# A change to a kernel

A Trainium2 kernel in raw Bass. Each change is traced through the code before it is run; then its result is given, and at the end why.

## The inputs

From the reference program:

~~~python
kernel_name = 'mk_audio_tower_d2_tok_audfeat512_r4_ba1c73'
~~~

The reference program's inputs, by name, type and shape:

~~~text
x: float32 [32, 750, 64]
L0_tok_W: float32 [1024, 128]
L0_tok_b: float32 [128]
L0_tok_gamma: float32 [128]
L0_tok_beta: float32 [128]
L0_attn_A_log: float32 [128, 16]
L0_attn_ln_gamma: float32 [128]
L0_attn_ln_beta: float32 [128]
L0_attn_delta_W: float32 [128, 1]
L0_attn_delta_b: float32 [1]
L0_attn_B_W: float32 [128, 2048]
L0_attn_B_b: float32 [2048]
L0_attn_C_W: float32 [128, 2048]
L0_attn_C_b: float32 [2048]
L0_attn_D_W: float32 [128, 128]
L0_attn_D_b: float32 [128]
L0_attn_D_scale: float32 [128]
L0_attn_key_W: float32 [128, 64]
L0_attn_key_b: float32 [64]
L0_attn_recall_W: float32 [64, 128]
L0_attn_recall_b: float32 [128]
L0_attn_gate_W: float32 [128, 1]
L0_attn_gate_b: float32 [1]
L0_attn_M: float32 [64, 64]
L0_ffn_w_gating: float32 [128, 6]
L0_ffn_gamma: float32 [128]
L0_ffn_w1: float32 [6, 128, 512]
L0_ffn_w2: float32 [6, 512, 128]
L1_attn_qkv_w: float32 [384, 128]
L1_attn_qkv_b: float32 [384]
L1_attn_rpb: float32 [16, 13]
L1_attn_proj_w: float32 [128, 128]
L1_attn_proj_b: float32 [128]
L1_ffn_router_w: float32 [11, 128]
L1_ffn_W1: float32 [6, 128, 341]
L1_ffn_b1: float32 [6, 341]
L1_ffn_W2: float32 [6, 341, 128]
L1_ffn_b2: float32 [6, 128]
~~~

## The kernel

This version passes the check below. Parts that the changes do not touch are left out, as marked.

~~~python
import math
from contextlib import ExitStack
import concourse.bass as bass
from concourse import mybir
def audio_tower(nc, t, out):
    f32 = mybir.dt.float32
    f32r = mybir.dt.float32r
    ALU = mybir.AluOpType
    ACT = mybir.ActivationFunctionType
    AX = mybir.AxisListType.X
    B, L, D = out.shape
    CB = 4
    NCH = B // CB
    NP = NCH // 2
    CT = CB * L
    TOK = B * L
    G = L + 1
    NS = 16
    NE = 6
    HID = 512
    HT = HID // D
# ... lines 22 to 28 left out
    LG0 = 400
    TS = 128
    NTILE = (TOK + NE * (TS - 1)) // TS
    NTILE += NTILE % 2
    NTHR = -(-TOK // TS)
    SCALE = float(D // HEADS) ** -0.5
    EPS = 1e-5
# ... lines 36 to 45 left out
    with ctx:
        def sb(name, shape, dt=f32):
            return ctx.enter_context(nc.sbuf_tensor("s_" + name, shape, dt))
        def sem(name):
            return ctx.enter_context(nc.semaphore(name))
        xfm = sb("xfm", [128, TOK])
        xnfm = sb("xnfm", [128, TOK])
        H = sb("H", [L, B, D])
        cols = sb("cols", [128, NCOL])
        rows = sb("rows", [128, 4, D])
        ident = sb("ident", [128, 128])
# ... lines 57 to 63 left out
        stat = sb("stat", [L, 2, CB, 6])
        mv = sb("mv", [L, 2, CB, 2])
        rstd = sb("rstd", [L, 2, CB])
        rstd2 = sb("rstd2", [L, 2, CB])
        pa = sb("pa", [L, 2, CB])
        mhalf = sb("mhalf", [L, CB])
        xs = sb("xs", [L, 2, CB, D])
# ... lines 71 to 74 left out
        A_neg = sb("A_neg", [128, NS])
        A_c = sb("A_c", [128, NS])
        gate = sb("gate", [L, B])
        slot = sb("slot", [L, B], mybir.dt.uint32)
# ... lines 79 to 86 stand in the diff
        def take(*shape, parts=128):
            n = 1
            for s in shape:
                n *= s
            view = R[0:parts, taken[0]:taken[0] + n]
            taken[0] += n
            assert taken[0] <= R_COLS
            if len(shape) > 1:
                ax = "abcd"[:len(shape)]
                view = view.rearrange("p (" + " ".join(ax) + ") -> p " + " ".join(ax),
                                      **{x: s for x, s in zip(ax, shape)})
            return view
        def bank(b, parts=128, n=CT):
# ... lines 100 to 111 left out
        def wait_apart(eng, s, value):
            eng.wait_ge(s, value)
            eng.sem_inc(apart, 1)
        class Tally:
            def __init__(self, eng, s):
                self.eng, self.sem, self.base, self.n = eng, s, 0, 0
            def add(self, ins):
                self.n += 1
                return ins.then_inc(self.sem, 1)
            def wait(self, apart=False):
                (wait_apart(self.eng, self.sem, self.base + self.n) if apart
                 else self.eng.wait_ge(self.sem, self.base + self.n))
            def loop(self, trips, per):
                start = self.base + self.n
                with self.eng.Fori(0, trips) as i:
                    self.base, self.n = start + i * per, 0
                    yield i
                    assert self.n == per, (self.n, per)
                self.base, self.n = start + trips * per, 0
        def stage_end(eng, k):
            eng.drain().then_inc(stage_done, 1)
            eng.wait_ge(stage_done, 4 * k)
        def fm(tile, c):
            return tile[:, bass.ds(c * CT, CT)]
        def seqs(tile, c):
            return tile[:, bass.ds(c * CB, CB), :]
        def col(name, k=0):
            return cols[:, at[name] + k:at[name] + k + 1]
        class Norm:
            def __init__(self, tag, n):
                self.n = n
                self.var_ready = sem(tag + "_var_ready")
                self.rstd_ready = sem(tag + "_rstd_ready")
                self.xs_ready = sem(tag + "_xs_ready")
# ... lines 146 to 151 stand in the diff
            step.wait(True)
            for j in range(CB):
                ins = dve.bn_aggr(mv[:, u, j, :], stat[:, u, j, :])
            ins.then_inc(nm.var_ready, 1)
        def norm_pool(pool, nm, step, u, c, ready, two):
            step.add(pool.tensor_scalar(pa[:, u, :], mv[:, u, :, 1], 1.0, EPS, ALU.mult, ALU.add))
            step.wait()
            last = pool.tensor_tensor(rstd[:, u, :], pa[:, u, :], mhalf[:, :], ALU.pow)
            if two:
                step.add(last)
                step.wait()
                step.add(pool.tensor_tensor(pa[:, u, :], rstd[:, u, :], rstd[:, u, :], ALU.mult))
                step.wait()
                step.add(pool.tensor_tensor(pa[:, u, :], pa[:, u, :], mv[:, u, :, 1], ALU.mult))
                step.wait(True)
                step.add(pool.tensor_scalar(pa[:, u, :], pa[:, u, :], 1.0, EPS, ALU.mult, ALU.add))
                step.wait()
# ... lines 169 to 181 stand in the diff
            if keep is None:
                wait_apart(act, nm.xT_ready, nm.n * (c + 1))
            for j in range(CB):
# ... lines 185 to 191 stand in the diff
                if w:
                    pe.wait_ge(nm.xs1_ready, c + 3)
                else:
                    pe.wait_ge(nm.xs_ready, c + 1)
                pe.wait_ge(nm.xT_free, nm.n * c + w + 1)
# ... lines 197 to 199 left out
                ins.then_inc(nm.xT_ready, 1)
        def norm_copies(act, nm, u, c, banks, scale=None, bias=None, dst=xfm, hi=None):
            for w in range(nm.n):
                wait_apart(act, nm.xT_ready, 2 * nm.n + nm.n * c + w + 1)
# ... lines 204 to 211 left out
                ins.then_inc(nm.xT_free, 1)
        fresh()
        w_emb = take(4, 2, D)
        xg = take(2, 4, CB * G)
# ... lines 216 to 223 stand in the diff
        mv0 = take(2, CB, 2, parts=L)
        rstd0 = take(2, CB, parts=L)
# ... lines 226 to 238 left out
        NPAIR = NS // 2
# ... lines 240 to 264 left out
        lg = take(B, NE, parts=L)
        nC = Norm("c", 1)
        hm_mm = sem("hm_mm")
        sig_ready = sem("sig_ready")
        hm_free = sem("hm_free")
        cF_ready = sem("cF_ready")
# ... lines 271 to 278 stand in the diff
        r3 = take(B, parts=L)
# ... lines 280 to 308 stand in the diff
        xt_ready = [sem("xt_ready0"), sem("xt_ready1")]
        xT_mm = sem("xT_mm")
# ... lines 311 to 315 left out
        o_mm = sem("o_mm")
        ot_ready = sem("ot_ready")
# ... lines 318 to 323 stand in the diff
        W_AT = R_COLS - B * D - W_COLS
        taken[0] = W_AT
# ... lines 326 to 392 left out
        def _(sp):
            sp.dma_start(w_emb, t["w_emb"]).then_inc(w_emb_ready, 16)
            for u in range(2):
                sp.dma_start(xg[:, u], t["xg"][u]).then_inc(xg_ready[u], 16)
            sp.dma_start(cols[:, :], t["cols"]).then_inc(cols_ready, 16)
            sp.dma_start(ident[:, :], t["ident"]).then_inc(wload, 16)
            sp.dma_start(rows[:, :, :], t["rows"]).then_inc(wload, 16)
            sp.dma_start(wprep[:, 0:3, :], t["w_full"]).then_inc(wload, 16)
            sp.dma_start(wprep[0:64, 3, :], t["key_WT"]).then_inc(wload, 16)
            sp.dma_start(wprep[0:64, 4, 0:64], t["M_T"]).then_inc(wload, 16)
            sp.dma_start(wprep[0:64, 5, :], t["recall_W"]).then_inc(wload, 16)
            sp.dma_start(keyb[:, :], t["key_b"]).then_inc(wload, 16)
            sp.dma_start(smallw[:, 0:NE + NPART], t["smallw"]).then_inc(wload, 16)
            sp.dma_start(prio[:, :], t["prio"]).then_inc(wload, 16)
            with sp.Fori(1, NP) as i:
                for u in range(2):
# ... lines 409 to 434 stand in the diff
                    sp.dma_start(out[bass.ds((i * 2 + u) * CB, CB)].rearrange("b l d -> l b d"), fo[:, u])\
                        .then_inc(out_done[u], 16)
            for u in range(2):
                sp.wait_ge(out_done[u], 16 * (NP + 1))
        @block.gpsimd
        def _(pool):
# ... lines 441 to 449 stand in the diff
                    wait_apart(pool, nA0[0], i * 2 + u + 1)
                    step.add(pool.tensor_scalar(pa[:, u, :], mv0[:, u, :, 1], 1.0, EPS, ALU.mult, ALU.add))
                    step.wait()
                    pool.tensor_tensor(rstd0[:, u, :], pa[:, u, :], mhalf[:, :], ALU.pow).then_inc(nA0[1], 1)
            def rstd_stream(i):
                for u in range(2):
                    wait_apart(pool, nA.var_ready, i * 2 + u + 1)
# ... lines 457 to 466 left out
            for i in step.loop(NP - 1, step.n - before_0):
                rstd_embed(i + 1)
# ... lines 469 to 475 stand in the diff
            def add_state(n, u):
                wait_apart(pool, prod_ready, n + 1)
                pool.dma_start(Y[:, :], bufC[:, u], accum_op=ALU.add, max_dma_last_dim=TOK // 2 * 4)\
                    .then_inc(Y_added, 16)
                pool.wait_ge(Y_added, 16 * n + 16)
            with pool.Fori(0, NPAIR - 1) as i:
# ... lines 482 to 510 stand in the diff
            def add_experts(f, lo, hi, first_wait=None):
                for layer, e, j in FFN[lo:hi]:
                    if (layer, j) == (2, FT - 1):
# ... lines 514 to 518 left out
                        a3, t3 = (x.rearrange("p (j l) -> p j l", j=CB) for x in (facc, ftmp[:, e % 2]))
                        other = bb.rearrange("p (j o) -> p j o", o=1).to_broadcast([D, CB, L]) if e == 0 else a3
# ... lines 521 to 527 stand in the diff
                    pool.tensor_tensor(z[:, 1, 0:NPART], euler, z[:, 0, 0:NPART], ALU.pow).then_inc(rt_exp, 1)
                if att:
# ... lines 530 to 537 stand in the diff
                    add_experts(f, 0, 17, c - 1 if out else None)
                if att:
                    for o in range(1, K):
                        wait_apart(pool, pb_free, c * K + o + 1)
                        pool.tensor_tensor(pv[:, u], pv[:, u], pv_t[:, o % 2], ALU.add).then_inc(pv_add, 1)
                        if o < K - 1:
                            wait_apart(pool, pv_add, c * (K - 1) + o)
                    if ffn:
                        add_experts(f, 17, 27)
                    wait_apart(pool, nF.var_ready, c + 1)
# ... lines 548 to 561 stand in the diff
            pool_chunk(NCH - 2, 0)
            pool_chunk(NCH - 1, 1, nxt=False)
            pool_chunk(NCH, 0, att=False)
            stage_end(pool, 5)
        @block.scalar
        def _(act):
            act.wait_ge(cols_ready, 16)
            act.activation(A_pos[:, :], cols[:, at["A_log"]:at["A_log"] + NS], ACT.Exp).then_inc(prep_act, 1)
            act.sem_inc(y_fm_ready, 2)
            act.sem_inc(nA.xT_free, 2)
            def load_table(func, k):
                act.activation(unused[:, k:k + 1], ident[:, 0:1], func)
# ... lines 574 to 584 left out
            act.sem_inc(nA.xs1_ready, 2)
# ... lines 586 to 620 left out
            def silus(i, first=False):
                for u in range(2):
                    n = i * 2 + u
                    act.wait_ge(B_free, n + 1)
                    for h in range(NH):
                        wait_apart(act, bc_mm, n * 2 * NH + h + 1)
                        act.activation(group(bufB, u, h), psum[:, h * HB:(h + 1) * HB, 0:CT], ACT.Silu,
                                       bias=cols[:, bass.ds(n + at["B_b"], 1)], scale=1.0,
# ... lines 629 to 631 left out
                    for h in range(NH):
                        wait_apart(act, bc_mm, n * 2 * NH + NH + h + 1)
                        act.activation(group(bufC, u, h), psum[:, h * HB:(h + 1) * HB, 0:CT], ACT.Silu,
                                       bias=cols[:, bass.ds(n + at["C_b"], 1)], scale=1.0).then_inc(bc_free, 1)
# ... lines 636 to 647 left out
            act.sem_inc(nC.xT_free, 2)
            def gates(i):
                for u in range(2):
                    act.wait_ge(hm_mm, i * 2 + u + 1)
                    act.wait_ge(hm_free, i * 2 + u + 1)
                    act.activation(sig[:, u], bank(2 + u), ACT.Sigmoid, bias=col("gate_b"), scale=1.0)\
# ... lines 654 to 660 stand in the diff
            act.sem_inc(nC.xs1_ready, 2)
            gates(0)
            gates(1)
            with act.Fori(1, NP - 1) as i:
                gates(i + 1)
# ... lines 666 to 674 stand in the diff
                act.wait_ge(hT_mm, t + 1)
                act.wait_ge(h_mm, t + 3)
                act.activation(hid[:, u], psum[:, 2 + u, 0:HID], ACT.Gelu).then_inc(hid_ready, 1)
            def rows_out(t, u, stored=None):
                if stored is not None:
                    act.wait_ge(ot_stored[u], stored)
                act.wait_ge(o_mm, t + 3)
                act.activation(ot[:, u], psum[:, 6 + u, 0:D], ACT.Copy).then_inc(ot_ready, 1)
# ... lines 683 to 694 left out
            act.sem_inc(nE.xT_free, 2)
# ... lines 696 to 698 left out
            act.sem_inc(nF.xT_free, 2)
            act.sem_inc(f_free, 2)
            def gelus(f, lo, hi):
                for layer, e, j in FFN[lo:hi]:
                    if layer == 1:
# ... lines 704 to 707 left out
                        act.activation(fh[0:kk, e % 3, j], bank(j % 2 if e % 2 == 0 else (j + 1) % 2, kk), ACT.Gelu,
                                       bias=col("b1", 2 * e + j) if j < 2 else b1b[:, e:e + 1], scale=1.0)\
                            .then_inc(f_free, 1)
            def act_chunk(c, u, att=True, ffn=True, nxt=True):
                f = c - 1
                if att:
                    for k, b in enumerate((6, 7, 3)):
                        act.wait_ge(qkv_mm, c * 3 + k + 1)
                        act.activation(qkv[:, u, k], bank(b), ACT.Identity,
                                       bias=qb if k == 0 else col("qkv_b", k),
                                       scale=SCALE if k == 0 else 1.0).then_inc(qkv_ready, 1)
# ... lines 719 to 752 left out
        def _(dve):
# ... lines 754 to 816 left out
            before_1 = step.n
# ... lines 818 to 900 left out
            dve.sem_inc(hm_free, 2)
            dve.sem_inc(cT_free, 2)
            dve.sem_inc(lg_free, 2)
            def memory_read(i):
                for u in range(2):
                    c = i * 2 + u
                    dve.wait_ge(sig_ready, c + 1)
                    dve.wait_ge(cT_ready, c + 1)
                    step.add(dve.scalar_tensor_tensor(cF[:, u], bank(u), mem_b[:, 0:1], sig[:, u], ALU.add, ALU.mult))
                    step.wait()
                    dve.sem_inc(hm_free, 1)
                    dve.tensor_tensor(cF[:, u], cF[:, u], fm(Y, c), ALU.add).then_inc(cF_ready, 1)
            def onto_stream(i):
                for u in range(2):
                    c = i * 2 + u
                    dve.wait_ge(cT_ready, c + 3)
# ... lines 917 to 967 stand in the diff
            step.wait()
            tt(r1, r1, r4, ALU.mult)
            tt(r3, r3, r4, ALU.mult)
            tt(r3, r3, r1, ALU.add)
            step.add(dve.tensor_scalar(r3, r3, 1e-9, None, ALU.add))
            step.wait()
# ... lines 974 to 1013 stand in the diff
                dve.wait_ge(hT_mm, t + 3)
                dve.tensor_copy(hidT[:, u].rearrange("p j t -> p (j t)"), psum[:, 4 + u, 0:HID]).then_inc(hidT_ready, 1)
# ... lines 1016 to 1021 left out
            hidden_copy(NTILE - 2, 0)
# ... lines 1023 to 1029 stand in the diff
                step.add(dve.tensor_tensor(seqs(H, c), seqs(H, c), seqs(OG, c), ALU.add))
                step.wait(True)
                norm_stats(dve, nE, step, seqs(H, c), u)
            def normed_e(c, u):
                dve.wait_ge(nE.rstd_ready, c + 1)
                norm_apply(dve, nE, u, c)
            dve.sem_inc(fo_free, 2)
            dve.sem_inc(facc_add, 2)
            for u in range(2):
                dve.sem_inc(out_done[u], 16)
# ... lines 1040 to 1185 left out
            before_1 = step.n
# ... lines 1187 to 1196 left out
        def _(pe):
# ... lines 1198 to 1220 left out
            def to_fm(nm, i, banks):
                for u in range(2):
                    norm_transposes(pe, nm, u, i * 2 + u, banks)
# ... lines 1224 to 1279 left out
            pe.sem_inc(cT_ready, 2)
            pe.sem_inc(nC.xT_ready, 2)
            def read_memory(i):
                for u in range(2):
                    c = i * 2 + u
                    pe.wait_ge(hm_free, c + 1)
                    pe.matmul(bank(u), w_mem[:, :], fm(Y, c), start=True, stop=True)
                    pe.matmul(bank(2 + u), wprep[:, 2, :], fm(Y, c), start=True, stop=True).then_inc(hm_mm, 1)
            def memory_tm(i):
                for u in range(2):
                    c = i * 2 + u
                    pe.wait_ge(cF_ready, c + 1)
                    pe.wait_ge(cT_free, c + 1)
                    for j in range(CB):
                        ins = pe.transpose(bank_tm(4 + u)[:, j, :], cF[:, u, j * L:(j + 1) * L], ident[:, :])
                    ins.then_inc(cT_ready, 1)
            def logits(i):
                for u in range(2):
                    c = i * 2 + u
                    pe.wait_ge(nC.xT_free, 2 + c + 1)
                    pe.wait_ge(lg_free, c + 1)
                    for j in range(CB):
                        ins = pe.matmul(psum[0:L, 6 + u, LG0 + j * NE:LG0 + (j + 1) * NE],
                                        lgx[:, u, j * L:(j + 1) * L], smallw[:, 0:NE], start=True, stop=True)
                    ins.then_inc(lg_mm, 1)
            pe.sem_inc(lg_mm, 2)
# ... lines 1306 to 1328 stand in the diff
                if keep:
                    pe.reg_mov(e_old[u], e_new[u])
                pe.reg_load(e_new[u], tile_e[0:1, bass.ds(t, 1)])
# ... lines 1332 to 1343 left out
            def layer2(t, u, e):
                pe.wait_ge(hidT_ready, t + 1)
                pe.wait_ge(ot_ready, t + 1)
                for j in range(HT):
# ... lines 1348 to 1354 stand in the diff
                layer1(t, u, expert(e_new[u]))
                if more:
# ... lines 1357 to 1378 left out
            pe.sem_inc(nE.xT_ready, 2)
# ... lines 1380 to 1383 left out
            def ffn(f, lo, hi):
# ... lines 1385 to 1495 left out
def kernel(**inp):
# ... lines 1497 to 1500 left out
    B, S, C = a["x"].shape
    L = (S - 16) // 8 + 1
    G, D, CB, NS, NE, K, HEADS = L + 1, 128, 4, 16, 6, 7, 16
    f = np.float32
    def c_(x):
        return np.ascontiguousarray(x)
# ... lines 1507 to 1529 left out
    t["smallw"] = c_(np.concatenate([a["L0_ffn_w_gating"], a["L1_ffn_router_w"].T], axis=1))
    t["prio"] = c_(np.broadcast_to(np.arange(16, 0, -1).astype(f)[None], (128, 16)))
# ... lines 1532 to 1541 stand in the diff
    cw = a["L0_attn_C_W"].reshape(D, D, NS).transpose(2, 0, 1)
    t["wBC"] = c_(np.stack([bw, cw], axis=2).reshape(NS // 2, 2, D, 2, D).transpose(0, 2, 1, 3, 4))
    t["w1"] = c_(a["L0_ffn_w1"].transpose(1, 0, 2))
# ... lines 1545 to 1563 left out
    parts = [(6,), (5, 1), (4, 2), (4, 1, 1), (3, 3), (3, 2, 1), (3, 1, 1, 1), (2, 2, 2), (2, 2, 1, 1),
             (2, 1, 1, 1, 1), (1, 1, 1, 1, 1, 1)]
# ... lines 1566 to 1578 left out
~~~

## The check

Each version is built for the chip and then run in the instruction-level simulator with its race detector on. The run must end, and the outputs must be finite and agree with the reference within bounds. A version can fail by a data race, a semaphore race, a deadlock, NaN or inf, wrong values, a read of memory that it has not written, or a refusal by the build. The simulator fills memory that was never written with NaN and refuses most reads of bytes that still belong to an earlier tile.

## Change 1, to the kernel above

~~~diff
--- before.py
+++ after.py
@@ -79,8 +79,12 @@
         R_COLS = 10 * TOK + 1
         R = sb("R", [128, R_COLS])
         psum = ctx.enter_context(nc.psum_tensor("psum", [128, 8, 512], f32))
-        x_sorted = nc.dram_tensor("x_sorted", (NTILE * TS, D), f32, kind="Internal").ap()
-        y_sorted = nc.dram_tensor("y_sorted", (NTILE * TS, D), f32, kind="Internal").ap()
+        XD = D + 4
+        RX = TOK + TS
+        EMPTY = NE // 2 * RX
+        XROWS = EMPTY + TS
+        x_sorted = nc.dram_tensor("x_sorted", (XROWS, XD), f32, kind="Internal").ap()
+        y_rows = nc.dram_tensor("y_rows", (TOK + XROWS, D), f32, kind="Internal").ap()
         taken = [0]
         def fresh():
             taken[0] = 0
@@ -146,6 +150,7 @@
                 self.xs1_ready = sem(tag + "_xs1_ready")
                 self.xT_ready = sem(tag + "_xT_ready")
                 self.xT_free = sem(tag + "_xT_free")
+                self.rstd, self.rstd2 = rstd, rstd2
         def norm_stats(dve, nm, step, src, u):
             for j in range(CB):
                 step.add(dve.bn_stats(stat[:, u, j, :], src[:, j, :]))
@@ -169,13 +174,21 @@
                 wait_apart(pool, nm.xs1_ready, c + 1)
                 last = pool.tensor_tensor(rstd2[:, u, :], pa[:, u, :], mhalf[:, :], ALU.pow)
             last.then_inc(ready, 1)
+        def norm_args(dve, step, u):
+            var = mv[:, u, :, 1]
+            step.add(dve.tensor_scalar(pa2[:, u, 0, :], var, EPS, None, ALU.add))
+            step.add(dve.tensor_scalar(pa2[:, u, 1, :], var, 1.0 + EPS, EPS * EPS, ALU.mult, ALU.add))
+            step.wait(True)
+            step.add(dve.reciprocal(inv2, pa2[:, u, 0, :]))
+            step.wait()
+            return dve.tensor_tensor(pa2[:, u, 1, :], pa2[:, u, 1, :], inv2, ALU.mult)
         def norm_apply(dve, nm, u, c, two=False):
             dve.wait_ge(nm.xT_ready, nm.n * (c + 1))
             if two:
                 dve.wait_ge(nm.xs1_ready, c + 1)
             for j in range(CB):
                 ins = dve.tensor_scalar(xs[:, u, j, :], H[:, bass.ds(c * CB + j, 1), :].rearrange("p a d -> p (a d)"),
-                                        mv[:, u, j, 0:1], rstd[:, u, j:j + 1], ALU.subtract, ALU.mult)
+                                        mv[:, u, j, 0:1], nm.rstd[:, u, j:j + 1], ALU.subtract, ALU.mult)
             ins.then_inc(nm.xs_ready, 1)
         def norm_second(act, nm, u, c, keep=None):
             wait_apart(act, nm.xs_ready, c + 1)
@@ -185,7 +198,7 @@
                 dst = xs1[:, u, j, :]
                 if keep is not None:
                     dst = keep[:, bass.ds(c * CB + j, 1), :].rearrange("p a d -> p (a d)")
-                ins = act.activation(dst, xs[:, u, j, :], ACT.Identity, scale=rstd2[:, u, j:j + 1], bias=0.0)
+                ins = act.activation(dst, xs[:, u, j, :], ACT.Identity, scale=nm.rstd2[:, u, j:j + 1], bias=0.0)
             ins.then_inc(nm.xs1_ready, 1)
         def norm_transposes(pe, nm, u, c, banks):
             for w in range(nm.n):
@@ -216,8 +229,7 @@
         y_fm = take(2, CT)
         yn = take(2, CB, D, parts=L)
         xs1 = take(2, CB, D, parts=L)
-        zeros = take(NTILE * D)
-        zeros_ready, fill_done = sem("zeros_ready"), sem("fill_done")
+        fill_done = sem("fill_done")
         nA = Norm("a", 2)
         nA0 = sem("a_var0_ready"), sem("a_rstd0_ready")
         stat0 = take(2, CB, 6, parts=L)
@@ -271,8 +283,13 @@
         cT_ready = sem("cT_ready")
         cT_free = sem("cT_free")
         lg_mm, lg_free = sem("lg_mm"), sem("lg_free")
+        BP = 2 * CB
+        pa2 = take(2, 2, CB, parts=L)
+        rs2 = take(2, 2, CB, parts=L)
+        mhalf2 = take(2, CB, parts=L)
+        inv2 = take(CB, parts=L)
+        nC.rstd, nC.rstd2 = rs2[:, :, 0], rs2[:, :, 1]
         ex = take(B, NE, parts=L)
-        oh = take(B, NE, parts=L)
         cand = take(B, NE, parts=L)
         r1 = take(B, parts=L)
         r2 = take(B, parts=L)
@@ -280,29 +297,38 @@
         r4 = take(B, parts=L)
         prio = sb("prio", [128, 16])
         rt_a, rt_b = sem("rt_a"), sem("rt_b")
-        ohE = take(NE, B, parts=L)
-        cum = take(NE, B, parts=L)
-        rest = take(NE, B, parts=L)
+        ohE = take(NP, NE, BP, parts=L)
+        ohS = take(NE, BP, parts=L)
+        cum = take(NP, NE, BP, parts=L)
+        rank = take(NE, BP, parts=L)
+        rest = take(NE, BP, parts=L)
         before = take(L, parts=L)
         ones = take(L, parts=L)
-        thr = take(NTHR, parts=L)
-        tile_no = take(NTILE, parts=L)
-        row_n = take(NE, parts=L)
-        over = take(NE, NTHR, parts=L)
-        n_tiles = take(NE, parts=L)
-        start = take(NE, parts=L)
-        base = take(NE, parts=L)
-        t_cmp = take(NTILE, NE - 1, parts=L)
-        t_exp = take(NTILE, parts=L)
-        tile_e = sb("tile_e", [L, NTILE], mybir.dt.int32)
-        cnt_mm, cnt_dve, slot_ready = sem("cnt_mm"), sem("cnt_dve"), sem("slot_ready")
+        sign = take(NE, parts=L)
+        first_n = take(NE, parts=L)
+        token = take(B, XD - D, parts=L)
+        thr = take(NE, NTHR, parts=1)
+        tile_no = take(NTILE, parts=1)
+        tile_at = take(NTILE, NE, parts=1)
+        over = take(NE, NTHR, parts=1)
+        n_tiles = take(NE, parts=1)
+        start = take(1 + NE, parts=1)
+        shift = take(NE, parts=1)
+        t_cmp = take(NTILE, NE + 1, parts=1)
+        t_oh = take(NTILE, NE, parts=1)
+        t_exp = take(NTILE, parts=1)
+        t_off = take(NTILE, parts=1)
+        tile_x = take(NTILE, parts=1).bitcast(mybir.dt.int32)
+        ids = take(NTILE).bitcast(mybir.dt.uint32)
+        tile_e = sb("tile_e", [1, NTILE], mybir.dt.int32)
+        rt_const, token_ready, ones_ready = sem("rt_const"), sem("token_ready"), sem("ones_ready")
+        cnt_mm, cum_ready, cnt_read = sem("cnt_mm"), sem("cum_ready"), sem("cnt_read")
+        tile_ready, slot_ready, id_ready = sem("tile_ready"), sem("slot_ready"), sem("id_ready")
         w1 = take(NE, HID)
         w2 = take(NE, HT, D)
-        XN = take(B, D, parts=L)
-        xt = take(2, D)
+        XN = take(B, XD, parts=L)
+        xt = take(2, XD)
         xeT = take(2, TS)
-        hid = take(2, HID)
-        hidT = take(2, HT, TS)
         ot = take(2, D)
         w12_ready = sem("w12_ready")
         scat_done = sem("scat_done")
@@ -318,6 +344,10 @@
         ot_stored = [sem("ot_stored0"), sem("ot_stored1")]
         og_ready = [sem("og_ready0"), sem("og_ready1")]
         d_end = taken[0]
+        fresh()
+        hid = take(2, HID)
+        hidT = take(2, HT, TS)
+        assert taken[0] <= 6 * CT
         taken[0] = R_COLS - B * D
         OG = take(B, D, parts=L)
         W_COLS = 3 * D + D + K * OH + K * D + OH + CT + NE * FF + 3 * NE * D + NE + D + NE + NE * D
@@ -409,26 +439,45 @@
                     sp.wait_ge(y_mm, i * 2 + u + 1)
                     sp.dma_start(xg[:, u], t["xg"][bass.ds(i * 2 + u, 1)].rearrange("a p j n -> (a p) j n"))\
                         .then_inc(xg_ready[u], 16)
-            with sp.Fori(0, NPAIR) as i:
+            def load_pair(i):
                 sp.wait_ge(w_split, i + 1)
                 sp.dma_start(wBC[:, :, :, :], t["wBC"][bass.ds(i, 1)].rearrange("a p u k d -> (a p) u k d"))\
                     .then_inc(wBC_ready, 16)
+            load_pair(0)
+            load_pair(1)
+            sp.dma_start(x_sorted.rearrange("(p a) d -> p (a d)", p=128),
+                         t["x_init"].rearrange("(p a) d -> p (a d)", p=128)).then_inc(fill_done, 16)
+            with sp.Fori(2, NPAIR) as i:
+                load_pair(i)
             sp.wait_ge(stage_done, 4 * 2)
+            for dst, name in ((token, "token"), (before, "before"), (first_n, "first_n"),
+                              (rest, "rest"), (sign, "sign"), (thr, "thr"), (tile_no, "tile_no"),
+                              (tile_at, "tile_at")):
+                sp.dma_start(dst, t[name]).then_inc(rt_const, 16)
             sp.dma_start(w1, t["w1"]).then_inc(w12_ready, 16)
             sp.dma_start(w2, t["w2"]).then_inc(w12_ready, 16)
-            for dst, name in ((before, "before"), (thr, "thr"), (tile_no, "tile_no"), (rest, "rest")):
-                sp.dma_start(dst, t[name]).then_inc(w12_ready, 16)
             for dst, name in ((w_qkv, "w_qkv"), (w_proj, "w_proj"), (sel, "sel"), (spread, "spread"),
                               (rpb_w, "rpb_w"), (posc, "posc")):
                 sp.dma_start(dst, t[name]).then_inc(wE_ready, 16)
             for dst, name in ((v1, "v1"), (v2, "v2"), (v2b, "v2b"), (b1b, "b1b"), (b2, "b2"), (pw, "pw"),
                               (pwb, "pwb")):
                 sp.dma_start(dst, t[name]).then_inc(wF_ready, 16)
+            sp.wait_ge(tile_ready, 2)
+            x_at = [sp.alloc_register("x_at0"), sp.alloc_register("x_at1")]
             sp.wait_ge(scat_done, 16 * B)
             with sp.Fori(0, NTILE // 2) as i:
                 for u in range(2):
-                    sp.wait_ge(xT_mm, i * 2 + u + 1)
-                    sp.dma_start(xt[:, u], x_sorted[bass.ds((i * 2 + u) * TS, TS)]).then_inc(xt_ready[u], 16)
+                    sp.reg_load(x_at[u], tile_x[0:1, bass.ds(i * 2 + u, 1)])
+                    sp.wait_ge(id_ready, i * 2 + u + 1)
+                    sp.dma_start(xt[:, u], x_sorted[bass.ds(sp.snap(x_at[u], min_val=0, max_val=EMPTY), TS)])\
+                        .then_inc(xt_ready[u], 16)
+            for u in range(2):
+                sp.wait_ge(ot_stored[u], 16 * (NTILE // 2))
+            for c in range(NCH):
+                if c >= 2:
+                    sp.wait_ge(og_ready[c % 2], 16 * (c // 2))
+                sp.dma_start(seqs(OG, c), y_rows[c * CT:(c + 1) * CT].rearrange("(b l) d -> l b d", l=L))\
+                    .then_inc(og_ready[c % 2], 16)
             with sp.Fori(0, NP) as i:
                 for u in range(2):
                     sp.wait_ge(out_ready, i * 2 + u + 1)
@@ -441,9 +490,6 @@
             step = Tally(pool, pool_step)
             step.add(pool.memset(mhalf[:, :], -0.5))
             step.wait()
-            pool.memset(zeros, 0.0).then_inc(zeros_ready, 1)
-            pool.wait_ge(zeros_ready, 1)
-            pool.dma_start(x_sorted.rearrange("(p a) d -> p (a d)", p=128), zeros).then_inc(fill_done, 16)
             step.wait(True)
             def rstd_embed(i):
                 for u in range(2):
@@ -469,7 +515,6 @@
                 rstd_stream(i + 1)
                 split_x(i)
             split_x(NP - 1)
-            pool.wait_ge(fill_done, 16)
             stage_end(pool, 1)
             pool.memset(Y[:, :], 0.0).then_inc(Y_zero, 1)
             pool.wait_ge(Y_zero, 1)
@@ -482,29 +527,42 @@
                 for u in range(2):
                     add_state(i * 2 + u, u)
             stage_end(pool, 2)
-            for i in step.loop(NP, 2 * 5):
-                for u in range(2):
-                    wait_apart(pool, nC.var_ready, i * 2 + u + 1)
-                    norm_pool(pool, nC, step, u, i * 2 + u, nC.rstd_ready, True)
+            def rstd_c(c):
+                pool.wait_ge(nC.var_ready, c + 1)
+                wait_apart(pool, nC.xs1_ready, c + 1)
+                pool.tensor_tensor(rs2[:, c % 2], pa2[:, c % 2], mhalf2, ALU.pow).then_inc(nC.rstd_ready, 1)
+            def scatter(i, lo, hi):
+                for b in range(i * BP + lo, i * BP + hi):
+                    pool.indirect_dma_start(x_sorted, bass.IndirectOffsetOnAxis(ap=slot[:, b:b + 1], axis=0),
+                                            XN[:, b, :], None).then_inc(scat_done, 16)
+            step.add(pool.memset(mhalf2, -0.5))
+            step.wait(True)
+            pool.wait_ge(rt_const, 8 * 16)
+            pool.tensor_copy(XN[:, :, D:XD], token).then_inc(token_ready, 1)
+            pool.wait_ge(token_ready, 1)
+            pool.wait_ge(fill_done, 16)
+            for c in range(4):
+                rstd_c(c)
+            for i in range(NP):
+                pool.wait_ge(nC.xs1_ready, 2 + 2 * i + 2)
+                pool.wait_ge(slot_ready, i + 1)
+                if i < NP - 2:
+                    scatter(i, 0, 1)
+                    rstd_c(2 * i + 4)
+                    scatter(i, 1, 2)
+                    rstd_c(2 * i + 5)
+                    scatter(i, 2, BP)
+                else:
+                    scatter(i, 0, BP)
             stage_end(pool, 3)
-            pool.wait_ge(slot_ready, 1)
-            for b in range(B):
-                pool.indirect_dma_start(x_sorted, bass.IndirectOffsetOnAxis(ap=slot[:, b:b + 1], axis=0),
-                                        XN[:, b, :], None).then_inc(scat_done, 16)
-            with pool.Fori(0, NTILE // 2) as i:
-                for u in range(2):
-                    wait_apart(pool, ot_ready, i * 2 + u + 3)
-                    pool.dma_start(y_sorted[bass.ds((i * 2 + u) * TS, TS)], ot[:, u]).then_inc(ot_stored[u], 16)
+            for n in range(NTILE):
+                pool.wait_ge(id_ready, 2 + n + 1)
+                pool.wait_ge(ot_ready, n + 3)
+                pool.indirect_dma_start(y_rows, bass.IndirectOffsetOnAxis(ap=ids[:, n:n + 1], axis=0),
+                                        ot[:, n % 2], None).then_inc(ot_stored[n % 2], 16)
             for u in range(2):
                 pool.wait_ge(ot_stored[u], 16 * (NTILE // 2))
             stage_end(pool, 4)
-            def gather(c):
-                if c >= 2:
-                    pool.wait_ge(og_ready[c % 2], 16 * CB * (c // 2))
-                for b in range(c * CB, (c + 1) * CB):
-                    pool.indirect_dma_start(OG[:, b, :], None, y_sorted,
-                                            bass.IndirectOffsetOnAxis(ap=slot[:, b:b + 1], axis=0))\
-                        .then_inc(og_ready[c % 2], 16)
             def rstd_e(c, u):
                 wait_apart(pool, nE.var_ready, c + 1)
                 norm_pool(pool, nE, step, u, c, nE.rstd_ready, False)
@@ -521,7 +579,7 @@
                         pool.tensor_tensor(a3, t3, other, ALU.add).then_inc(facc_add, 1)
             step.add(pool.memset(euler, math.e))
             step.wait(True)
-            def pool_chunk(c, u, att=True, ffn=True, out=True, nxt=True, gathers=()):
+            def pool_chunk(c, u, att=True, ffn=True, out=True, nxt=True):
                 f = c - 1
                 if ffn:
                     pool.wait_ge(rt_max, f + 1)
@@ -530,8 +588,6 @@
                     wait_apart(pool, nE.xs_ready, c + 1)
                     h = seqs(H, c)
                     pool.tensor_tensor(h, h, rows[0:L, 2:3, :].to_broadcast([L, CB, D]), ALU.add).then_inc(bias_added, 1)
-                for g in gathers:
-                    gather(g)
                 if att and nxt:
                     rstd_e(c + 1, 1 - u)
                 if ffn:
@@ -548,14 +604,10 @@
                     norm_pool(pool, nF, step, u, c, nF.rstd_ready, False)
                 if ffn:
                     add_experts(f, 27 if att else 17, NF)
-            gather(0)
-            gather(1)
             rstd_e(0, 0)
-            gather(2)
-            gather(3)
-            pool_chunk(0, 0, ffn=False, out=False, gathers=(4, 5))
+            pool_chunk(0, 0, ffn=False, out=False)
             before_1 = step.n
-            pool_chunk(1, 1, out=False, gathers=(6, 7))
+            pool_chunk(1, 1, out=False)
             for i in step.loop(NP - 2, 2 * (step.n - before_1)):
                 for u in range(2):
                     pool_chunk(i * 2 + 2 + u, u)
@@ -654,7 +706,7 @@
                         .then_inc(sig_ready, 1)
             def logits_in(i):
                 for u in range(2):
-                    norm_second(act, nC, u, i * 2 + u, XN)
+                    norm_second(act, nC, u, i * 2 + u, XN[:, :, 0:D])
                 for u in range(2):
                     act.wait_ge(lg_mm, i * 2 + u + 1)
                     norm_copies(act, nC, u, i * 2 + u, (6, 7), dst=lgx)
@@ -666,9 +718,10 @@
                 logits_in(i - 1)
             logits_in(NP - 2)
             logits_in(NP - 1)
-            stage_end(act, 3)
             act.wait_ge(rt_a, 1)
             act.activation(ex, lg, ACT.Exp).then_inc(rt_b, 1)
+            load_table(ACT.Gelu, 0)
+            stage_end(act, 3)
             act.sem_inc(hid_ready, 2)
             act.sem_inc(ot_ready, 2)
             def gelu(t, u):
@@ -917,51 +970,109 @@
                     step.add(dve.tensor_tensor(seqs(H, c), bank_tm(4 + u), seqs(H, c), ALU.add))
                     step.wait()
                     dve.sem_inc(cT_free, 1)
-                    norm_stats(dve, nC, step, seqs(H, c), u)
+                    for j in range(CB):
+                        step.add(dve.bn_stats(stat[:, u, j, :], seqs(H, c)[:, j, :]))
+                    step.wait(True)
+                    for j in range(CB):
+                        step.add(dve.bn_aggr(mv[:, u, j, :], stat[:, u, j, :]))
+                    step.wait(True)
+                    norm_args(dve, step, u).then_inc(nC.var_ready, 1)
             def normed(i):
                 for u in range(2):
                     dve.wait_ge(nC.rstd_ready, i * 2 + u + 1)
                     norm_apply(dve, nC, u, i * 2 + u, True)
-            def logits_tm(i):
-                for u in range(2):
-                    c = i * 2 + u
-                    dve.wait_ge(lg_mm, c + 3)
-                    dve.tensor_copy(lg[:, bass.ds(c * CB, CB), :],
-                                    psum[0:L, 6 + u, LG0:LG0 + CB * NE].rearrange("p (j e) -> p j e", j=CB))\
-                        .then_inc(lg_free, 1)
+            def by_seq(x, n=BP):
+                return x.rearrange("p (b o) -> p b o", o=1).to_broadcast([L, n, NE])
+            def by_expert(x):
+                return x.rearrange("p (e o) -> p e o", o=1).to_broadcast([L, NE, BP])
+            def tt(o, a, b, op):
+                step.add(dve.tensor_tensor(o, a, b, op))
+                step.wait()
+            order = prio[0:L, 0:NE].rearrange("p (o e) -> p o e", o=1)
+            def choose(i):
+                at8 = bass.ds(i * BP, BP)
+                lg8, c8, m1, m3 = lg[:, at8, :], cand[:, at8, :], r1[:, at8], r3[:, at8]
+                oh8, cum8 = (x[:, bass.ds(i, 1)].rearrange("p a e k -> p (a e) k") for x in (ohE, cum))
+                dve.wait_ge(lg_mm, i * 2 + 4)
+                step.add(dve.tensor_copy(lg8.rearrange("p (u j) e -> p u (j e)", u=2),
+                                         psum[0:L, 6:8, LG0:LG0 + CB * NE]))
+                step.wait()
+                dve.sem_inc(lg_free, 2)
+                step.add(dve.tensor_reduce(m1, lg8, AX, ALU.max))
+                step.wait()
+                tt(c8, lg8, by_seq(m1), ALU.is_equal)
+                tt(c8, c8, order.to_broadcast([L, BP, NE]), ALU.mult)
+                step.add(dve.tensor_reduce(m3, c8, AX, ALU.max))
+                step.wait()
+                tt(oh8.rearrange("p e k -> p k e"), c8, by_seq(m3), ALU.is_equal)
+                dve.tensor_tensor_scan(cum8.rearrange("p e k -> p (e k)"), rest.rearrange("p e k -> p (e k)"),
+                                       oh8.rearrange("p e k -> p (e k)"), 0.0, ALU.mult, ALU.add).then_inc(cum_ready, 1)
+                step.add(dve.tensor_tensor(ohS, oh8, by_expert(sign), ALU.mult))
+            def place(i):
+                cum8 = cum[:, bass.ds(i, 1)].rearrange("p a e k -> p (a e) k")
+                dve.wait_ge(cum_ready, i + 1)
+                dve.wait_ge(cnt_mm, i + 1)
+                dve.tensor_tensor(rank, cum8, by_expert(psum[0:L, 0, LG0:LG0 + NE]), ALU.add).then_inc(cnt_read, 1)
+                dve.wait_ge(cnt_read, i + 1)
+                step.wait()
+                tt(rank, rank, ohS, ALU.mult)
+                step.add(dve.tensor_reduce(r2[:, 0:BP], rank.rearrange("p e k -> p k e"), AX, ALU.add))
+                step.wait()
+                dve.tensor_copy(slot[:, bass.ds(i * BP, BP)], r2[:, 0:BP]).then_inc(slot_ready, 1)
+            def per_tile(x, n=NE):
+                return x.rearrange("p (o e) -> p o e", o=1).to_broadcast([1, NTILE, n])
             memory_read(0)
             onto_stream(0)
-            before_1 = step.n
             memory_read(1)
             normed(0)
             onto_stream(1)
-            for i in step.loop(NP - 2, step.n - before_1):
-                memory_read(i + 2)
-                logits_tm(i)
-                normed(i + 1)
-                onto_stream(i + 2)
-            logits_tm(NP - 2)
+            step.add(dve.memset(ones, 1.0))
+            step.add(dve.memset(start[:, 0:1], 0.0))
+            step.wait()
+            dve.sem_inc(ones_ready, 1)
+            dve.wait_ge(rt_const, 8 * 16)
+            before_1 = step.n
+            memory_read(2)
+            choose(0)
+            normed(1)
+            place(0)
+            onto_stream(2)
+            for i in step.loop(NP - 3, step.n - before_1):
+                memory_read(i + 3)
+                choose(i + 1)
+                normed(i + 2)
+                place(i + 1)
+                onto_stream(i + 3)
+            choose(NP - 2)
             normed(NP - 1)
-            logits_tm(NP - 1)
-            stage_end(dve, 3)
-            def per_e(x):
-                return x.rearrange("p (b o) -> p b o", o=1).to_broadcast([L, B, NE])
-            def tt(o, a, b, op):
-                step.add(dve.tensor_tensor(o, a, b, op))
-                step.wait()
-            step.add(dve.tensor_reduce(r1, lg, AX, ALU.max))
+            place(NP - 2)
+            choose(NP - 1)
+            place(NP - 1)
+            dve.wait_ge(cnt_mm, NP + 1)
+            tt(over, psum[0:1, 0, LG0:LG0 + NE].rearrange("p (e o) -> p e o", o=1).to_broadcast([1, NE, NTHR]),
+               thr, ALU.is_gt)
+            step.add(dve.tensor_reduce(n_tiles, over, AX, ALU.add))
             step.wait()
-            dve.tensor_tensor(lg, lg, per_e(r1), ALU.subtract).then_inc(rt_a, 1)
+            step.add(dve.tensor_tensor_scan(start[:, 1:1 + NE], ones[0:1, 0:NE], n_tiles, 0.0, ALU.mult, ALU.add))
+            step.wait()
+            step.add(dve.tensor_tensor(shift, sign[0:1], start[:, 0:NE], ALU.mult))
+            tt(t_cmp, tile_no.rearrange("p (t o) -> p t o", o=1).to_broadcast([1, NTILE, NE + 1]),
+               per_tile(start, NE + 1), ALU.is_ge)
+            step.add(dve.tensor_reduce(t_exp, t_cmp[:, :, 1:NE], AX, ALU.add))
+            step.add(dve.tensor_tensor(t_oh, t_cmp[:, :, 0:NE], t_cmp[:, :, 1:NE + 1], ALU.subtract))
+            step.add(dve.scalar_tensor_tensor(tile_at, per_tile(shift), -float(TS), tile_at, ALU.mult, ALU.add))
+            step.wait()
+            dve.tensor_copy(tile_e[:, :], t_exp).then_inc(tile_ready, 1)
+            tt(t_oh, t_oh, tile_at, ALU.mult)
+            step.add(dve.tensor_reduce(t_off, t_oh, AX, ALU.add))
+            step.wait()
+            dve.tensor_scalar(tile_x, t_off, float(EMPTY), None, ALU.add).then_inc(tile_ready, 1)
+            dve.tensor_tensor(lg, lg, by_seq(r1, B), ALU.subtract).then_inc(rt_a, 1)
             dve.wait_ge(rt_b, 1)
             step.add(dve.tensor_reduce(r2, ex, AX, ALU.add))
             step.add(dve.tensor_reduce(r1, ex, AX, ALU.max))
-            step.wait()
-            tt(oh, ex, per_e(r1), ALU.is_equal)
-            tt(cand, oh, prio[0:L, 0:NE].rearrange("p (o e) -> p o e", o=1).to_broadcast([L, B, NE]), ALU.mult)
-            step.add(dve.tensor_reduce(r3, cand, AX, ALU.max))
-            step.wait()
-            tt(oh, cand, per_e(r3), ALU.is_equal)
-            tt(cand, ex, oh, ALU.mult)
+            tt(cand.rearrange("p (i k) e -> p i k e", i=NP), ex.rearrange("p (i k) e -> p i k e", i=NP),
+               ohE.rearrange("p i e k -> p i k e"), ALU.mult)
             tt(cand, ex, cand, ALU.subtract)
             step.add(dve.tensor_reduce(r3, cand, AX, ALU.max))
             step.add(dve.reciprocal(r4, r2))
@@ -974,40 +1085,12 @@
             step.add(dve.reciprocal(r3, r3))
             step.wait()
             tt(gate[:, :], r1, r3, ALU.mult)
-            def per_b(x):
-                return x.rearrange("p (e o) -> p e o", o=1).to_broadcast([L, NE, B])
-            dve.wait_ge(w12_ready, 6 * 16)
-            step.add(dve.memset(ones, 1.0))
-            step.add(dve.tensor_copy(ohE, oh.rearrange("p b e -> p e b")))
-            step.wait()
-            step.add(dve.tensor_tensor_scan(cum.rearrange("p e b -> p (e b)"), rest.rearrange("p e b -> p (e b)"),
-                                            ohE.rearrange("p e b -> p (e b)"), 0.0, ALU.mult, ALU.add))
-            step.wait()
-            dve.tensor_copy(row_n, cum[:, :, B - 1]).then_inc(cnt_dve, 1)
-            dve.wait_ge(cnt_mm, 1)
-            n_all = psum[0:L, 1, 0:NE]
-            tt(over, n_all.rearrange("p (e o) -> p e o", o=1).to_broadcast([L, NE, NTHR]),
-               thr.rearrange("p (o k) -> p o k", o=1).to_broadcast([L, NE, NTHR]), ALU.is_gt)
-            step.add(dve.tensor_reduce(n_tiles, over, AX, ALU.add))
-            step.wait()
-            step.add(dve.tensor_tensor_scan(start, ones[:, 0:NE], n_tiles, 0.0, ALU.mult, ALU.add))
-            step.wait()
-            tt(start, start, n_tiles, ALU.subtract)
-            step.add(dve.scalar_tensor_tensor(base, start, float(TS), psum[0:L, 0, 0:NE], ALU.mult, ALU.add))
-            step.wait()
-            tt(cum, cum, per_b(base), ALU.add)
-            tt(cum, cum, ohE, ALU.mult)
-            step.add(dve.tensor_reduce(r2, cum.rearrange("p e b -> p b e"), AX, ALU.add))
-            step.wait()
-            dve.tensor_scalar(slot[:, :], r2, -1.0, None, ALU.add).then_inc(slot_ready, 1)
-            tt(t_cmp, tile_no.rearrange("p (t o) -> p t o", o=1).to_broadcast([L, NTILE, NE - 1]),
-               start[:, 1:NE].rearrange("p (o e) -> p o e", o=1).to_broadcast([L, NTILE, NE - 1]), ALU.is_ge)
-            step.add(dve.tensor_reduce(t_exp, t_cmp, AX, ALU.add))
-            step.wait()
-            dve.tensor_copy(tile_e[:, :], t_exp).then_inc(cnt_dve, 1)
+            stage_end(dve, 3)
+            dve.sem_inc(id_ready, 2)
             def tile_in(t, u):
+                dve.wait_ge(xT_mm, t + 3)
+                dve.tensor_copy(ids[:, bass.ds(t, 1)], xt[:, u, D:D + 1]).then_inc(id_ready, 1)
                 dve.wait_ge(h_mm, t + 1)
-                dve.wait_ge(xT_mm, t + 3)
                 dve.tensor_scalar(xeT[:, u], psum[:, u, 0:TS], col("ffn_gamma"), None, ALU.mult).then_inc(xeT_ready, 1)
             def hidden_copy(t, u):
                 dve.wait_ge(o_mm, t + 1)
@@ -1023,7 +1106,7 @@
             hidden_copy(NTILE - 1, 1)
             stage_end(dve, 4)
             def first_experts(c, u):
-                dve.wait_ge(og_ready[u], 8 * CB * (c - u) + 16 * CB)
+                dve.wait_ge(og_ready[u], 8 * (c - u) + 16)
                 g = gate[:, bass.ds(c * CB, CB)].rearrange("p (j o) -> p j o", o=1).to_broadcast([L, CB, D])
                 step.add(dve.tensor_tensor(seqs(OG, c), seqs(OG, c), g, ALU.mult))
                 step.wait()
@@ -1306,23 +1389,38 @@
             read_memory(0)
             memory_tm(0)
             read_memory(1)
-            with pe.Fori(1, NP - 1) as i:
-                memory_tm(i)
-                read_memory(i + 1)
-                to_fm(nC, i - 1, (6, 7))
-                logits(i - 1)
-            memory_tm(NP - 1)
-            to_fm(nC, NP - 2, (6, 7))
-            logits(NP - 2)
-            to_fm(nC, NP - 1, (6, 7))
-            logits(NP - 1)
+            def counts(i, total=False):
+                n = psum[0:L, 0, LG0:LG0 + NE]
+                if not total:
+                    pe.wait_ge(cum_ready, i + 1)
+                if i:
+                    pe.wait_ge(cnt_read, i)
+                pe.matmul(n, ones, first_n, start=True, stop=False)
+                for k in range(i):
+                    ins = pe.matmul(n, ones, cum[:, k, :, BP - 1], start=False, stop=(total and k == i - 1))
+                if not total:
+                    ins = pe.matmul(n, before, cum[:, i, :, BP - 1], start=False, stop=True)
+                ins.then_inc(cnt_mm, 1)
+            memory_tm(1)
+            read_memory(2)
+            to_fm(nC, 0, (6, 7))
+            logits(0)
+            pe.wait_ge(rt_const, 8 * 16)
+            pe.wait_ge(ones_ready, 1)
+            for i in range(NP):
+                if i + 2 < NP:
+                    memory_tm(i + 2)
+                if i + 3 < NP:
+                    read_memory(i + 3)
+                counts(i)
+                if i + 1 < NP:
+                    to_fm(nC, i + 1, (6, 7))
+                    logits(i + 1)
+            counts(NP, True)
             stage_end(pe, 3)
-            pe.wait_ge(cnt_dve, 1)
-            pe.matmul(psum[0:L, 0, 0:NE], before, row_n, start=True, stop=True)
-            pe.matmul(psum[0:L, 1, 0:NE], ones, row_n, start=True, stop=True).then_inc(cnt_mm, 1)
             def tile_in(t, u):
                 pe.wait_ge(xt_ready[u], 8 * (t - u) + 16)
-                pe.transpose(psum[:, u, 0:TS], xt[:, u], ident[:, :]).then_inc(xT_mm, 1)
+                pe.transpose(psum[:, u, 0:TS], xt[:, u, 0:D], ident[:, :]).then_inc(xT_mm, 1)
             e_new = [pe.alloc_register("e_new0"), pe.alloc_register("e_new1")]
             e_old = [pe.alloc_register("e_old0"), pe.alloc_register("e_old1")]
             def next_expert(t, u, keep=True):
@@ -1348,7 +1446,7 @@
                     ins = pe.matmul(psum[:, 6 + u, 0:D], hidT[:, u, j], w2[:, bass.ds(e, 1), j].rearrange("p a d -> p (a d)"),
                                     start=(j == 0), stop=(j == HT - 1))
                 ins.then_inc(o_mm, 1)
-            pe.wait_ge(cnt_dve, 2)
+            pe.wait_ge(tile_ready, 2)
             for s in (xT_mm, h_mm, hT_mm, o_mm):
                 pe.sem_inc(s, 2)
             def moe_step(t, u, more=True):
@@ -1532,10 +1630,24 @@
     TOK = B * L
     NTILE = (TOK + NE * 127) // 128
     NTILE += NTILE % 2
+    NTHR = -(-TOK // 128)
+    RX = TOK + 128
+    t["x_init"] = np.zeros((NE // 2 * RX + 128, D + 4), f)
+    t["x_init"][:, D] = TOK + np.arange(NE // 2 * RX + 128)
+    t["token"] = np.zeros((L, B, 4), f)
+    t["token"][:, :, 0] = np.arange(B)[None] * L + np.arange(L)[:, None]
+    s = np.where(np.arange(NE) % 2 == 0, 1, -1)
+    low = np.arange(NE) // 2 * RX
+    first_n = np.where(s > 0, low - 1, -(low + RX)).astype(f)
     t["before"] = np.triu(np.ones((L, L), f), 1)
-    t["thr"] = c_(np.broadcast_to(128 * np.arange(-(-TOK // 128)).astype(f)[None], (L, -(-TOK // 128))))
-    t["tile_no"] = c_(np.broadcast_to(np.arange(NTILE).astype(f)[None], (L, NTILE)))
-    rest = np.ones((L, NE, B), f)
+    t["first_n"] = np.zeros((L, NE), f)
+    t["first_n"][0] = first_n
+    t["sign"] = c_(np.broadcast_to(s.astype(f)[None], (L, NE)))
+    t["thr"] = (first_n[:, None] + 128 * np.arange(NTHR)[None]).astype(f)[None]
+    t["tile_no"] = np.arange(NTILE).astype(f)[None]
+    t["tile_at"] = (np.where(s > 0, low, low + RX - 128)[None] - NE // 2 * RX
+                    + 128 * s[None] * np.arange(NTILE)[:, None]).astype(f)[None]
+    rest = np.ones((L, NE, 8), f)
     rest[:, :, 0] = 0
     t["rest"] = rest
     bw = a["L0_attn_B_W"].reshape(D, D, NS).transpose(2, 0, 1)
~~~

### Trace

1. Hunks in order.
- DRAM: `x_sorted` becomes (XROWS, D+4); `y_rows` replaces `y_sorted`.
- `Norm` carries `rstd`/`rstd2`; nC points at `rs2`. New `norm_args` (`pa2`, `inv2`).
- `zeros` and its pool fill are removed; sp fills `x_sorted` from `x_init` on `fill_done`.
- New takes for the routing; `hid`, `hidT` move to offset 0 of `R` via `fresh()`.
- sp: eight constants on `rt_const`, tile loads at register `x_at`, OG loads on `og_ready`.
- pool: `rstd_c`, per-pair `scatter`, scatter of `ot` by `ids`; `gather` is removed.
- act: Exp moves before `stage_end(act, 3)`, plus a `load_table`.
- dve: `choose`, `place`, tile tables, `ids` copy.
- pe: `counts` in bank 0, columns 400 to 405.
- Host tables.

2. Sizes. The removed gathers ran 0 to 7, so NCH=8, B=32, NP=4, BP=8, matching `rest` (L,NE,8). `LG0 = 400` puts CT at or below 400. `rt_const` has eight DMAs, and all waits are on the full 128. `w12_ready` now reaches 32, not 96; the printed `6 * 16` wait is removed. No PE wait on `w12_ready` shows in the printed lines.

3. `norm_args`. rstd2 is (var/(var+eps)+eps)^-0.5 = ((var(1+eps)+eps²)/(var+eps))^-0.5, which `pa2[:,u,1]*inv2` forms before the pow. Could `pa2[:,u]` for chunk c+2 overwrite what `rstd_c(c)` reads? `normed(i)` waits `rstd_ready` 2i+u+1 and precedes `onto_stream(i+1)` in every trip, so no. The shared `inv2`: the last multiply is outside the tally, but in-order DVE steps with waits lie before the next reciprocal. `rs2` is overwritten only after `xs1_ready >= c+1` (primed 2), meaning `norm_second(c-2)` finished, and that waited on `xs_ready`.

4. Does bank 0 collide? PE order for i=0: memory_tm(2), read_memory(3), counts(0). `counts(0)` waits `cum_ready>=1`, posted in `choose(0)` after `memory_read(2)`. The remaining DVE read of bank 0 is `memory_read(3)`, u=0, c=6, which waits `sig_ready>=7` and `cT_ready>=7`. DVE runs `place(0)` (waits `cnt_mm>=1`) before `memory_read(3)`, so counts(0) is complete by then. `counts(1)` waits `cum_ready>=2`, from `choose(1)`, after `memory_read(3)`. `read_memory(3)` writes bank 0 before counts(0) on PE, and `place(0)` waits for counts(0); no read_memory follows. ACT's gates read banks 2 and 3 only. counts(0)'s `start=True` clears the written bits of bank 0; the Trainium skill, "PSUM — Partial Sum Buffer", states that this clears bits and keeps data, so the unread result of c=6 in columns 0 to CT stays readable. `counts(i)` waits `cnt_read>=i` before overwriting; the total waits 4.

5. Deadlock trace. DVE: mr0, os0, mr1, normed0, os1, mr2, choose0, normed1, place0, os2, then one loop trip (mr3, choose1, normed2, place1, os3), choose2, normed3, place2, choose3, place3.
- choose0 needs `lg_mm>=4`: logits(0), needing ACT `logits_in(0)`, after gates(2), needing read_memory(2). Available.
- PE memory_tm(2) needs `cF_ready` 5, 6 (mr2) and `cT_free` 5, 6 (os1). read_memory(3) needs `hm_free` 7, 8 = 2+6 after mr2. Met.
- normed1 needs `rstd_ready` 3, 4: `rstd_c(2)` waits `xs1_ready>=3`, from logits_in(0). It needs nC `xT_ready` at n(c+1); n=1, primed 2, so to_fm(0).
- Pool i=0 waits `xs1_ready>=4`, `slot_ready>=1` (place0), then `rstd_c(4)` needs `var_ready>=5` (os2) and `xs1_ready>=5` (logits_in(1), after gates(3), normed1). normed2 receives it. i=1: `rstd_c(6)` needs os3 and logits_in(2), which needs normed2. normed3 receives it.
- logits(1) needs `lg_free` 3, 4: `sem_inc(lg_free, 2)` in choose0. The chain closes without a cycle.
Tally per trip matches, the pre-loop block having the same five calls.

6. PSUM banks 6 and 7. choose(i) reads columns 400+ after `lg_mm>=2i+4`. Can `to_fm(nC, i+1, (6,7))` write those banks meanwhile? PE issues it after counts(i), which waited `cum_ready>=i+1`, later than the copy. ACT's `norm_copies` of pair i finished before logits(i) (`xT_free` wait). Ordered.

7. Slots. `sign`, `first_n`: even expert e: n = low-1+prior+cum, so first row is low. Odd: -(−(low+RX)+prior+cum) = low+RX−count, descending from low+RX−1. The pair holds at most TOK tokens in TOK+128 rows, so an ascending last tile overshoots by at most 127 and stays in the gap; the same holds for descending, though both partial tiles may share only filler rows or reach the other's tokens? Even tiles cover up to low+128·ceil(n0/128)−1 ≤ low+n0+126; odd tokens begin at low+RX−n1 ≥ low+n0+128. No token is reached. Both may cover the same filler row r, giving two scatters into `y_rows[TOK+r]`.

8. Following those duplicates. Unused tiles (t ≥ start[NE]) have `t_oh` all zero, so `tile_x` = EMPTY and ids = TOK+EMPTY+0..127. NTILE is the worst-case count, rounded to even; the used count is a sum of six ceilings, typically TOK/128+3, against TOK/128+about 6. So two or more consecutive tiles are empty and scatter to identical rows of `y_rows`. Pool's loop waits only `id_ready >= 2+n+1` and `ot_ready >= n+3`. `rows_out(t)` waits `ot_stored[u]`, ordering tile n behind n−2, same parity only. Tiles n and n+1 complete on different semaphores, and nothing makes scatter n+1 wait for scatter n. The Trainium skill, "DMA: Bandwidth & Descriptors", states that two DMAs on one queue are not ordered and only the completion semaphore orders them. This is a write-write overlap in DRAM on identical rows. The earlier version wrote disjoint `y_sorted` tiles. Is an indirect chain present? `ot_ready` for n+1 follows `ot_stored` for n−1, `o_mm`; PE `layer2(t)` waits `ot_ready>=t+1`, tile t−2. None includes scatter n's completion.

9. `xt`/`ids`. sp load t waits `id_ready>=t+1` (primed 2), the copy for t−2, which waited its transpose. The copy for t waits `xT_mm>=t+3`, which waited `xt_ready`. sp `reg_load` follows `tile_ready>=2`. Loads wait `scat_done` 16·B, and scatters waited `fill_done`. The fp32-to-uint32 copy converts small integers exactly.

10. OG loads. sp waits both `ot_stored` totals; every token row below TOK is written once, each token lying in one tile. `og_ready` counts: c=2 needs 32 = 8·2+16. sp does not wait `stage_done` 4; OG sits at the end of `R`, and whether it aliases stage-4 buffers depends on lines left out.

11. ACT. `load_table(ACT.Gelu, 0)` writes `unused[:,0:1]`. Exp waits `rt_a`, after all chooses. `hid` at offset 0 is written only after `stage_end(act, 3)`. Moved constants load after `stage_done` 8.

12. Weighing. No deadlock, unwritten read or illegal operand shows in the printed lines; the values of token rows look right. The open fault is step 8: unordered scatters from adjacent empty tiles, and possibly shared filler rows, into the same `y_rows` rows. It depends on the routing leaving two empty tiles, which is likely, and on the detector following indirect destinations, which the Trainium skill does not say. The forecast is a data race, with a pass as the close alternative.

Verdict before the run: it fails with a data race (chance of passing: 42 in 100).

### Result

The version failed with a data race.

~~~text
RaceCondition: Single-core race (core 0)
WRITE(y_rows) without proper synchronization with prior op WRITE(y_rows) that updates ot_stored0 to 224, but this WRITE only waited on ot_stored0 >= 208. Both are SDMA packets (numbered per (queue, engine) ring, over the whole run, in the order their producers registered them): prior is packet #72 on SWDGE queue 0 (qPoolDynamic) engine 0; current is packet #73 on SWDGE queue 0 (qPoolDynamic) engine 0: same ring (engine 0), but no packet from #72 up to (not including) #73 carries DMB or WB, and a bit on the later packet itself orders nothing before it. Remedy: DMB or WB on the earlier packet (o [cut]
Prior Instruction I-715 :  PL DMACopy out=[dt.float32@y_rows_set:[[128, 12288], [1, 128]]] in=[dt.float32@s_R_set+15663:[[29441, 128], [1, 128]], dt.uint32@s_R_set+4773:[[29441, 128], [1, 1]], R[Pool_last_index_713]] queue=qPoolDynamic mode=Copy oob_is_err=True cce_op=AluOpType.bypass single_packet=False ant_dge_precooked=False  update:S[ot_stored0]+=16
Current Instruction I-720 :  PL DMACopy out=[dt.float32@y_rows_set:[[128, 12288], [1, 128]]] in=[dt.float32@s_R_set+15791:[[29441, 128], [1, 128]], dt.uint32@s_R_set+4774:[[29441, 128], [1, 1]], R[Pool_last_index_718]] queue=qPoolDynamic mode=Copy oob_is_err=True cce_op=AluOpType.bypass single_packet=False ant_dge_precooked=False  update:S[ot_stored1]+=16
~~~

## Trying a fix

Step 8 found it. `ot_stored0` reaching 224 is tile 26's scatter; tile 27's, updating `ot_stored1`, had waited only for 208, tile 24's. Scatter n must wait for scatter n-1; n-2 is already covered. This also orders partner experts' shared filler rows.

~~~diff
--- before.py
+++ after.py
@@ -557,4 +557,6 @@
             stage_end(pool, 3)
             for n in range(NTILE):
+                if n:
+                    pool.wait_ge(ot_stored[(n - 1) % 2], 16 * ((n + 1) // 2))
                 pool.wait_ge(id_ready, 2 + n + 1)
                 pool.wait_ge(ot_ready, n + 3)
~~~

Tile 27 now waits for `ot_stored0` at 224, and every earlier scatter likewise waits for its neighbour. The counts start at zero, as the final 16 * (NTILE // 2) wait shows. Scatter n-1 is already issued, so no cycle arises, and the next increment of that semaphore is issued after the wait. The remaining risk is a hidden fault in the OG loads or stage 5, which the first run may not have reached. Chance of passing: 80 in 100.

The patched version passed the check.

The pass shows that with the neighbour's wait no race is reported on these inputs and that no later fault shows; the patched version was not run on a chip. It cures the fault but orders more than needed. At least 23 tiles are used, so only tiles from 23 on can be empty: waits from n = 24 would do, and earlier neighbours give up their overlap. "partner experts' shared filler rows" is false: no two used tiles share one.

## Why change 1 failed

The deciding rule stands in the message and in the Trainium skill, "DMA: Bandwidth & Descriptors": one queue does not order two DMAs' writes; waiting on the completion semaphore does.

A used tile reads a 128-row block of `x_sorted` that no other tile reads, and every row carries its own id. So two tiles name the same `y_rows` rows only when both are empty. Before the change, each tile wrote its own `y_sorted` block.

On a chip (not run) the failing version's writes would be unordered too, but the OG loads read only rows below TOK, so only the checker objects.

The trace in hindsight. Step 8 decided it.

Step 7, "Both may cover the same filler row r", is false: TOK = 2944 and RX = 3072, which is 24 tiles, and a pair with at most 2944 tokens uses at most 24. Step 12's "possibly shared filler rows" falls with it, in the failing version and the patched version alike.

Step 8, "TOK/128+about 6": NTILE = 28 = 23+5. "same parity only" holds for the wait in `rows_out` alone: the message also orders tile 27 behind even tile 24.

The result settles both doubts of step 12: the detector follows indirect destinations, and two tiles were empty. Step 8's count of used tiles was a guess; step 10 leaned on left-out lines.

To carry over. When direct stores become indirect scatters, work out the destination rows of padding and empty tiles too. If two scatters name the same rows and the later one is not ordered behind the earlier one's completion, as by a wait for its full completion count, their writes are unordered, and the race detector objects even when nothing reads those rows.
